# A change to a kernel

A Trainium2 kernel in raw Bass. Each change is traced through the code before it is run; then its result is given, and at the end why.

## The inputs

From the reference program:

~~~python
kernel_name = 'mk_cond_seq_d4_seqx_r4_2608f1'
~~~

The reference program's inputs, by name, type and shape:

~~~text
x: float32 [32, 64, 256]
cond_1024: float32 [32, 256]
mask_BxS_bf0: bool [32, 64]
L0_cond_w_adaln1: float32 [512, 256]
L0_cond_b_adaln1: float32 [512]
L0_cond_w_adaln2: float32 [512, 256]
L0_cond_b_adaln2: float32 [512]
L0_cond_wq: float32 [256, 256]
L0_cond_bq: float32 [256]
L0_cond_wk: float32 [256, 256]
L0_cond_bk: float32 [256]
L0_cond_wv: float32 [256, 256]
L0_cond_bv: float32 [256]
L0_cond_wo: float32 [256, 256]
L0_cond_bo: float32 [256]
L0_cond_w1: float32 [1024, 256]
L0_cond_b1: float32 [1024]
L0_cond_w2: float32 [256, 1024]
L0_cond_b2: float32 [256]
L1_cond_norm1_w: float32 [256]
L1_cond_norm1_b: float32 [256]
L1_cond_norm2_w: float32 [256]
L1_cond_norm2_b: float32 [256]
L1_cond_adaln1_W: float32 [256, 768]
L1_cond_adaln1_b: float32 [768]
L1_cond_adaln2_W: float32 [256, 768]
L1_cond_adaln2_b: float32 [768]
L1_cond_in_proj_W: float32 [256, 1024]
L1_cond_conv_w: float32 [512, 1, 4]
L1_cond_conv_b: float32 [512]
L1_cond_x_proj_W: float32 [512, 80]
L1_cond_dt_proj_W: float32 [16, 512]
L1_cond_dt_proj_b: float32 [512]
L1_cond_A_log: float32 [512, 32]
L1_cond_Dp: float32 [512]
L1_cond_out_proj_W: float32 [512, 256]
L1_cond_w1: float32 [256, 384]
L1_cond_w2: float32 [256, 384]
L1_cond_w3: float32 [384, 256]
L2_cond_Wqkv: float32 [256, 768]
L2_cond_Wproj: float32 [256, 256]
L2_cond_bproj: float32 [256]
L2_cond_W1: float32 [256, 1024]
L2_cond_b1: float32 [1024]
L2_cond_W2: float32 [1024, 256]
L2_cond_b2: float32 [256]
L2_cond_g1: float32 [256]
L2_cond_be1: float32 [256]
L2_cond_g2: float32 [256]
L2_cond_be2: float32 [256]
L2_cond_Wada: float32 [256, 1536]
L2_cond_bada: float32 [1536]
L3_cond_adaln_mamba_w: float32 [256, 768]
L3_cond_adaln_mamba_b: float32 [768]
L3_cond_adaln_mlp_w: float32 [256, 768]
L3_cond_adaln_mlp_b: float32 [768]
L3_cond_mlp_w1: float32 [256, 512]
L3_cond_mlp_w2: float32 [256, 512]
L3_cond_mlp_w3: float32 [512, 256]
L3_cond_fwd_in_w: float32 [256, 1024]
L3_cond_fwd_xproj_w: float32 [512, 640]
L3_cond_fwd_dt_bias: float32 [512]
L3_cond_fwd_A_log: float32 [512, 64]
L3_cond_fwd_D: float32 [512]
L3_cond_fwd_out_w: float32 [512, 256]
L3_cond_bwd_in_w: float32 [256, 1024]
L3_cond_bwd_xproj_w: float32 [512, 640]
L3_cond_bwd_dt_bias: float32 [512]
L3_cond_bwd_A_log: float32 [512, 64]
L3_cond_bwd_D: float32 [512]
L3_cond_bwd_out_w: float32 [512, 256]
~~~

## The kernel

This version passes the check below. Parts that the changes do not touch are left out, as marked.

~~~python
import itertools
from contextlib import ExitStack
import numpy as np
import concourse.bass as bass
from concourse import mybir
P = 128
D = 256
KC = D // P
BATCH, SEQ = 32, 64
TOKENS = BATCH * SEQ
T = 512
NBLK = TOKENS // T
BB = T // SEQ
PAIRS = BB // 2
TT = T // P
HEADS, HD = 16, 16
HPC = P // HD
MLP = 1024
DI = 512
DC = DI // P
# ... lines 21 to 81 left out
def pipe_jobs3(r):
# ... lines 83 to 108 left out
        jobs += [(f"dt{j}", DC, 3) for j in range(DC)] + [("bc", DC, 3 if closes(r) else 9)]
    if closes(r):
        jobs += [("down0", DC, 5)]
    if head:
        jobs += [("bt", 1, 3)] + [(f"dtx{t}", 1, 3) for t in range(TT)]
    return jobs
def pipe_jobs1(r):
    head, tail = r < RUNS - 1, r >= 2 and r % 2 == 0
    first, gated = r % 2 == 1 and head, r >= 3 and r % 2 == 1 or r == RUNS
    norms = tail or r % 2 == 1 and r > 0
    jobs = [(f"down{c}", MLP // P, 3) for c in range(KC)] if r == 0 else []
    if tail:
        jobs += [(f"ytb{j}", 1, 3) for j in range(DC)] + [(f"out{c}", DC, 3) for c in range(KC)]
    if norms:
        jobs += [("mean", KC, 3 if gated or tail and head else 10)]
    if head and r % 2 == 0:
        jobs += [("bc", DC, 3)]
    if r == RUNS:
        jobs += [("var", KC, 10)]
    if gated:
        jobs += [(f"gate{j}", KC, 3) for j in range(HIDDEN1)]
    if r < RUNS and norms:
        jobs += [("var", KC, 3 if tail or gated and not first else 16)]
    if gated and not first:
        jobs += [(f"up{j}", KC, 3) for j in range(HIDDEN1)]
    if first:
        jobs += [(f"in{j}", KC, 7 if r < 0 else 10) for j in range(DC - 1)] + [("in3", KC, 15 if gated else 12), ("bc", DC, 3)]
        jobs += [(f"up{j}", KC, 3) for j in range(HIDDEN1)] if gated else []
    if head:
        jobs += [(f"dt{j}", 1, 4) for j in range(DC)]
    if gated:
        jobs += [("down0", HIDDEN1, 3), ("down1", HIDDEN1, 8)]
    elif head and r % 2:
        jobs[-1] = ("dt3", 1, 16)
    if 0 <= r and r % 2 == 0 and head:
        jobs += [(f"z{j}", KC, 3) for j in range(DC)]
    if head:
        jobs += [("bt", 1, 3)] + [(f"dtx{t}", 1, 3) for t in range(TT)]
    return jobs
class Plan:
    def __init__(self, jobs, stride, start, end):
        self.at, t, self.stride = {}, 0, stride
        for name, pieces, gap in jobs:
            apart = HELD_APART if stride == 2 and pieces == MLP // P else stride
            self.at[name] = (t, pieces, apart)
            t += (pieces - 1) * apart + 1 + gap
        self.start = start
        self.spread = min((end - start) / t, 1.3)
    def piece(self, name, k):
        return self.start + int((self.at[name][0] + k * self.at[name][2]) * self.spread)
    def read(self, name, later):
        return self.piece(name, self.at[name][1] - 1) + later
class Pipe:
    def __init__(self, states, together, jobs, stride, starts):
        self.states, self.together, self.jobs = states, together, jobs
        self.steps = states * DC
        self.scans = RUNS * self.steps
# ... lines 166 to 177 stand in the diff
        head, tail = r < RUNS - 1, r >= 2 and r % 2 == 0
        first, gated = r % 2 == 1 and head, r >= 3 and r % 2 == 1 or r == RUNS
        norms = tail or r % 2 == 1 and r > 0
        pe += [f"{job[0]}@{r}" for job in pipe_jobs1(r)]
        a, v, g = [], [], []
        if r == 0:
            v += ["end0", "end1"]
        if 0 <= r < RUNS and r % 2 == 0:
            g += ["skip0", "skip1"]
        if tail:
            a += ["yt"]
            v += ["yt"] + [f"ytb{j}" for j in range(DC)] + ["out0", "x0", "out1", "x1"]
        if head and r % 2 == 0:
            a += ["silu_x"]
        if norms:
            a += ["square"] if not (first and gated) else []
            v += ["mean", "normed"]
            g += ["skip0", "skip1", "scaled", "h"] if r == 1 else ["scaled", "skip0", "h", "skip1"] if r % 2 else ["scaled", "h"]
        if head and r % 2 == 0:
            a += ["bc"]
        if r == RUNS:
            a += ["var", "rstd"]
        ups = [f"up{j}" for j in range(HIDDEN1)] if gated else []
        if gated:
            a += ["gate0", "square", "gate1", "gate2"] if first else [f"gate{j}" for j in range(HIDDEN1)] + ["silu_g"]
        if not first:
            v += ups
        if r < RUNS and norms:
            a += ["var", "rstd"]
        if first:
            v += [f"{d}{j}_{i}" for j in range(DC) for d, i in CONVOLVE] + ups if r >= 0 else [
                f"{d}{j}_{i}" for d in ("conv", "back") for j in range(DC) for i in range(1, 4)]
            g += [f"back{j}_{i}" for j in range(DC) for i in (2, 3)] if r >= 0 else []
            taps = [f"{n}{j}" for j in range(DC) for n in ("raw", "near", "far")] if r >= 0 else []
            a += [] if r >= 0 else [f"{n}{j}" for j in range(DC) for n in ("base", "mirror")]
            a += (["silu_g"] if gated else []) + taps[:9] + ["silu_x"] + taps[9:] + ["bc"]
        if head:
            a += ["softplus"]
            v += [f"dt{j}" for j in range(DC)]
            g += ["product0", "product1"]
        if gated:
            v += ["down0", "end0", "down1", "end1"]
        if 0 <= r and r % 2 == 0 and head:
            v += [f"z{j}" for j in range(DC)]
        if head:
            a += ["bt", "dtx0", "dtx1"] + (["silu_z"] if 0 <= r and r % 2 == 0 else [])
            v += ["dtx2", "dtx3"]
        for to, names in ((act, a), (dve, v), (pool, g)):
            to += [f"{n}@{r}" for n in names]
    return pe, act, dve, pool
def pipe_steps3():
    pe, act, dve, pool = [], [], [], []
    for r in range(-1, RUNS):
        run, head = 0 <= r < RUNS, r < RUNS - 1
        pe += [f"{job[0]}@{r}" for job in pipe_jobs3(r)]
        a, v, g = [], [], []
        if r == 0:
# ... lines 235 to 362 left out
def build(nc, a, out, c_rows):
# ... lines 364 to 367 left out
    with ctx:
# ... lines 369 to 381 left out
        IDENT = sb("ident", [P, P])
# ... lines 383 to 391 left out
        PS = ctx.enter_context(nc.psum_tensor("psum", [P, 8, T], f32))
# ... lines 393 to 424 left out
        YT1 = lambda r: region(WORK, 19456, TT, DI) if r < RUNS else region(WC, 6720, TT, DI)
# ... lines 426 to 429 left out
        AHEAD = {
            1: dict(dt=(region(WORK, 7168, DC, T), region(WA, 4096, DC, T)),
                    dtx=(region(WORK, 9216, TT, DI), region(WA, 2048, TT, DI)),
# ... lines 433 to 439 left out
                    b=[region(WC, 14912 + 128 * i, TT, 32) for i in range(2)],
# ... lines 441 to 446 left out
        YT3 = region(WA, 4096, TT, DI)
# ... lines 448 to 452 left out
        HALF = [slice(0, T // 2), slice(T // 2, T)]
# ... lines 454 to 457 left out
        AHEAD[3] = dict(
            dt=(region(WORK, 5120, DC, T), region(WORK, 7168, DC, T)),
            dtx=(region(WORK, 9216, TT, DI), region(WA, 2048, TT, DI)),
# ... lines 461 to 466 left out
            b=[region(WORK, 20480 + 256 * i, TT, 64) for i in range(2)],
# ... lines 468 to 472 left out
        most = PIPES[3].states
        diagonals = nc.dram_tensor("b_diagonals", (P * (most * P + 1),), f32, kind="Internal").ap()
        on_diagonal = diagonals.rearrange("(t x) -> t x", t=P)[:, 0:most * P].rearrange(
            "t (n c) -> t n c", c=P)[:, :, 0:1]
        squares = diagonals[0:P * most * P].rearrange("(t n c) -> t n c", n=most, c=P)
        NIL = region(WC, 14400, T)
        def by_chunk(ap):
            return ap.rearrange("p (t j) -> p j t", j=DC)
        mx = sb("row_max", [P, HEADS])
        inverse = sb("row_inverse", [P, PAIRS, HEADS])
        WQKVO = region(WA, 0, KC, 4 * D)
        W1A, W2A = region(WA, 2048, KC, MLP), region(WA, 4096, MLP // P, D)
        W1 = dict(inp=region(WC, 0, KC, 2 * DI), bc=region(WC, 2048, DC, 80), dt=region(WC, 2368, DI),
                  out=region(WC, 2880, DC, D))
        WM1 = dict(w1=region(WC, 3904, KC, 384), w2=region(WC, 4672, KC, 384), w3=region(WC, 5440, HIDDEN1, D))
        W3 = dict(x=region(WC, 0, KC, DI), dt=region(WC, 1024, DC, DI), bc=region(WC, 3072, DC, P),
                  z=region(WC, 3584, KC, DI), out=region(WC, 4608, DC, D))
        WM3 = dict(w1=region(WC, 6656, KC, 512), w2=region(WC, 7680, KC, 512), w3=region(WC, 8704, 4, D))
        ADA, at = {}, 0
        for s in SITES:
            if s["w"] not in ADA:
                n = a[s["w"]].shape[1]
                if s is SITES[SITES_AHEAD]:
                    at = 11264
                ADA[s["w"]] = region(WC, at, KC, n)
                at += KC * n
        def vec(name, c):
            return ZERO[:, 0:1] if name is None else VEC[:, VCOL[name] + c:VCOL[name] + c + 1]
        dma_cond, dma_small, dma_mask, dma_out = sem("dma_cond"), sem("dma_small"), sem("dma_mask"), sem("dma_out")
        dma_qkv, dma_mlp0, dma_rates = sem("dma_qkv0"), sem("dma_mlp0"), sem("dma_rates")
        dma_x = [sem(f"dma_x{b}") for b in range(NBLK)]
        dma_ada = {name: sem(f"dma_{name}") for name in ADA}
        dma_w = {l: sem(f"dma_weights{l}") for l in (1, 2, 3)}
        const_ready = sem("const_ready")
        cond_silu_ready = sem("cond_silu_ready")
        mods_psum = sem("mods_psum")
        mods_done = sem("mods_done")
        mods_copied = sem("mods_copied")
        vbd_zeroed = sem("vbd_zeroed")
        rank_zeroed = sem("rank_zeroed")
        steps = {l: {e: Steps(sem(f"{e}_steps{l}"), n)
                     for e, n in zip(("pe", "act", "dve", "pool"), attention_steps(ATTN[l]["gated"]))} for l in ATTN}
        pipe = {l: {e: Steps(sem(f"{e}_pipe{l}"), n) for e, n in zip(("pe", "act", "dve", "pool"), n4)}
                for l, n4 in ((1, pipe_steps1()), (3, pipe_steps3()))}
        END1 = pipe[1]["dve"].lead(f"end1@{RUNS}")
        dma_wx, dma_wz, dma_wo = (sem(f"dma_weights3_{n}") for n in ("x", "z", "out"))
        nil_made, dma_nil = sem("nil_made"), sem("dma_nil")
        diagonal_out = {l: sem(f"diagonal_out{l}") for l in (1, 3)}
        diagonal_loaded = {l: [sem(f"diagonal_loaded{l}_slot{s}") for s in range(2)] for l in (1, 3)}
        crow_out = {l: sem(f"crow_out{l}") for l in (1, 3)}
        c_loaded = {l: [sem(f"c_loaded{l}_slot{s}") for s in range(2)] for l in (1, 3)}
        scan_sems = {l: {n: sem(f"{n}{l}") for n in (
            "scaled_ready",
            "fourth_ready",
            "input_ready",
            "decay_ready",
            "state_ready",
            "prod_ready",
            "sum_done",
            "skip_added",
            "zeroed",
        )} for l in (1, 3)}
        block = ctx.enter_context(nc.Block())
        @block.sync
        def _(sp):
            def load(dst, src, s):
                sp.dma_start(dst, src).then_inc(s, 16)
            kp = "(k p) n -> p k n"
            def ada(name):
                load(ADA[name], a[name].rearrange(kp, p=P), dma_ada[name])
            def x_block(b):
                load(X[:, :, b * T:(b + 1) * T], a["x_t"].rearrange(kp, p=P)[:, :, b * T:(b + 1) * T], dma_x[b])
            x_block(0)
            load(COND[:, :, :], a["cond_t"].rearrange(kp, p=P), dma_cond)
            load(VEC[:, :], a["vectors"], dma_cond)
            ada("L0_cond_w_adaln1")
            for i, n in ((1, "wk"), (0, "wq"), (2, "wv"), (3, "wo")):
                load(WQKVO[:, :, i * D:(i + 1) * D], a[f"L0_cond_{n}"].rearrange(kp, p=P), dma_qkv)
            load(IDENT[:, :], a["ident"], dma_small)
            load(HMASK[:, :], a["head_mask"], dma_small)
            ada("L0_cond_w_adaln2")
            x_block(1)
            mask = a["mask"].rearrange("(p r) m -> r p m", r=2)
            for r in range(2):
                load(KEYU8[64 * r:64 * r + 64, :, :],
                     mask[r].unsqueeze(0).broadcast_to([64, BATCH // 2, SEQ]), dma_mask)
            for name in ADA:
                if not name.startswith("L0"):
                    ada(name)
            load(W1A, a["L0_cond_w1"].rearrange(kp, p=P), dma_mlp0)
            load(W2A, a["L0_cond_w2"].rearrange(kp, p=P), dma_mlp0)
            for b in range(2, NBLK):
                x_block(b)
            load(A1[:, :, :], a["L1_cond_A_log"].rearrange(kp, p=P), dma_rates)
            sp.wait_ge(nil_made, 1)
            sp.dma_start(squares.rearrange("t (a n) c -> t a (n c)", n=TT),
                         NIL.unsqueeze(1).broadcast_to([P, most // TT, T])).then_inc(dma_nil, 16)
            sp.wait_ge(rank_zeroed, 1)
            xp = a["L1_cond_x_proj_W"].rearrange(kp, p=P)
            load(W1["inp"], a["L1_cond_in_proj_W"].rearrange(kp, p=P), dma_w[1])
            load(W1["bc"], xp, dma_w[1])
            load(W1["dt"][0:16, :], a["L1_cond_dt_proj_W"], dma_w[1])
            load(W1["out"], a["L1_cond_out_proj_W"].rearrange(kp, p=P), dma_w[1])
            for n in ("w1", "w2", "w3"):
                load(WM1[n], a[f"L1_cond_{n}"].rearrange(kp, p=P), dma_w[1])
            def c_row(l, r, rows):
                sp.wait_ge(pipe[l]["act"].semaphore, pipe[l]["act"].lead(f"bc@{r - 1}"))
                sp.dma_start(c_rows[r % 2, 0:PIPES[l].states, :], rows).then_inc(crow_out[l], 16)
            def spread_c(l, p):
                r, i = divmod(p, PIPES[l].states // 2)
                if i == 0:
                    sp.wait_ge(crow_out[l], 16 * (r + 1))
                if p >= 2:
                    sp.wait_ge(scan_sems[l]["prod_ready"], 2 * p - 2)
                sp.dma_start(AHEAD[l]["c"][:, p % 2, :, :],
                             c_rows[r % 2, 2 * i:2 * i + 2, :].unsqueeze(0).broadcast_to([P, 2, T])
                             ).then_inc(c_loaded[l][p % 2], 16)
            def store_diagonals(l, r):
                per_slot = PIPES[l].states // 4 - MADE_HERE // 2
                sp.wait_ge(pipe[l]["act"].semaphore, pipe[l]["act"].lead(f"bt@{r - 1}"))
# ... lines 593 to 595 left out
                sp.dma_start(on_diagonal[:, 0:PIPES[l].states, :],
                             AHEAD[l]["b"][r % 2][:, SCALED, :].unsqueeze(2),
                             allow_slow_non_contiguous=True).then_inc(diagonal_out[l], 16)
            def load_diagonals(l, p):
                r, i = divmod(p, PIPES[l].states // 2)
# ... lines 601 to 610 left out
            for p in range(RUNS * PIPES[1].states // 2):
                r, i = divmod(p, PIPES[1].states // 2)
# ... lines 613 to 616 left out
                if i == PIPES[1].states // 2 - 1 and r + 1 < RUNS:
                    store_diagonals(1, r + 1)
            sp.wait_ge(scan_sems[1]["prod_ready"], RUNS * PIPES[1].states)
# ... lines 620 to 653 left out
            for p in range(RUNS * PIPES[3].states // 2):
                r, i = divmod(p, PIPES[3].states // 2)
# ... lines 656 to 676 left out
                if i == PIPES[3].states // 2 - 1 and r + 1 < RUNS:
                    store_diagonals(3, r + 1)
            for i in range(2):
                after("dve", f"end_{i}")
                last = slice((NBLK - 1) * T + i * T // 2, (NBLK - 1) * T + (i + 1) * T // 2)
# ... lines 682 to 685 left out
        def _(pe):
            def pipeline(l):
                pl, st, ss, buf = PIPES[l], pipe[l], scan_sems[l], AHEAD[l]
                mine = st["pe"]
                pe.wait_ge(dma_w[l], 16 * NW[l])
                def made(engine, name):
                    pe.wait_ge(st[engine].semaphore, st[engine].lead(name))
                reader = {}
                def claim(bank, *readers):
                    for engine, name in reader.get(bank, ()):
# ... lines 696 to 704 left out
                def jobs_of(r):
                    plan, banks = pl.plans[r], itertools.cycle((0, 1, 2, 3) if r < 0 else (7,) if r < RUNS else (5, 6, 7))
                    def product(name, readers, weights, moving, ready=None, rows=P):
                        bank = next(banks)
                        for k in range(len(moving)):
# ... lines 710 to 714 left out
                            last = nc.tensor.matmul(PS[0:rows, bank, :], weights[k], moving[k],
                                                    start=(k == 0), stop=(k == len(moving) - 1))
                        last.then_inc(mine.sem(f"{name}@{r}"), 1)
                    def turn(name, readers, ready, blocks, width=P, rows=P):
# ... lines 719 to 722 left out
                        for i, ap in enumerate(blocks):
                            last = nc.tensor.transpose(PS[:, bank, i * width:(i + 1) * width], ap,
                                                       IDENT[0:rows, 0:rows])
                        last.then_inc(mine.sem(f"{name}@{r}"), 1)
                    return product, turn, lambda engine, name: (engine, f"{name}@{r}")
                def chunk(w, j):
                    return [w[:, k, j * P:(j + 1) * P] for k in range(w.shape[1])]
                def tail(r, product, turn, by, yt, w, loaded=None):
# ... lines 731 to 733 left out
                    def gated(k):
                        if k == 0 and loaded:
                            loaded()
                        made("dve", f"ytb{TT - 1}@{r}")
                    for i in range(TT):
                        yield from turn(f"ytb{i}", [by("dve", f"ytb{i}")], sums_copied,
# ... lines 740 to 749 left out
                def scaled_inputs(r, turn, by):
                    for t in range(TT):
                        yield from turn(f"dtx{t}", [by("act" if t < 2 else "dve", f"dtx{t}")],
                                        lambda: made("pool", f"product{t // 2}@{r}"),
                                        [buf["soft"](r)[:, j, t * P:(t + 1) * P] for j in range(DC)])
                def beside1(r):
                    product, turn, by = jobs_of(r)
                    head, ends = r < RUNS - 1, r >= 2 and r % 2 == 0
                    norm1, gated = r % 2 == 1 and head, r >= 3 and r % 2 == 1 or r == RUNS
                    norms = ends or r % 2 == 1 and r > 0
# ... lines 760 to 768 left out
                    if ends:
                        yield from tail(r, product, turn, by, YT1(r), W1["out"])
                    if norms:
                        yield from mean(r, product, by, nb, first(lambda: made("dve", f"x1@{r}")) if ends else None)
# ... lines 773 to 810 left out
                    if head:
                        yield from turn("bt", [by("act", "bt")], lambda: made("act", f"bc@{r}"),
                                        [XDBL[0:80, t * P:(t + 1) * P] for t in range(TT)], 80, 80)
                        yield from scaled_inputs(r, turn, by)
                def beside3(r):
                    product, turn, by = jobs_of(r)
# ... lines 817 to 833 left out
                    if r >= 1:
                        yield from tail(r, product, turn, by, YT3, W3["out"],
# ... lines 836 to 874 left out
                    if head:
                        yield from turn("bt", [by("act", "bt")], lambda: made("act", f"bc@{r}"),
                                        [BCROW[0:64, t * P:(t + 1) * P] for t in range(TT)], 64, 64)
                        yield from scaled_inputs(r, turn, by)
# ... lines 879 to 886 left out
                def finish():
# ... lines 888 to 895 left out
                                last = nc.tensor.matmul(PS[:, banks[g // n], at:at + T // 2], weights[k], moving[k],
                                                        start=(k == 0), stop=(k == len(moving) - 1))
                        last.then_inc(mine.sem(name), 1)
                    def average(name, bank, reads, of):
                        products(name, (bank,), reads, [([MEAN[:, :]] * KC, of)])
                    for i in range(2):
                        made("act", f"yt_{i}")
                        made("dve", f"yt_{i}")
                        for bank in (4 + 2 * i, 5 + 2 * i):
                            claim(bank, ("dve", f"ytb_{i}"))
                        for t in (2 * i, 2 * i + 1):
                            for k in range(DC):
                                last = nc.tensor.transpose(PS[:, 4 + t, k * P:(k + 1) * P],
                                                           YT3[:, t, k * P:(k + 1) * P], IDENT[:, :])
                        last.then_inc(mine.sem(f"ytb_{i}"), 1)
                    pe.wait_ge(dma_wo, 16 * (RUNS - 1))
                    for i in range(2):
                        made("dve", f"ytb_{i}")
                        products(f"out_{i}", (i,), [("dve", f"x_{i}")],
                                 [(chunk(W3["out"], c), [YG[:, k, HALF[i]] for k in range(DC)]) for c in range(KC)])
                    for i in range(2):
                        made("dve", f"x_{i}")
                        average(f"mean_{i}", 2 + i, [("dve", f"mean_{i}")],
                                [X[:, k, b + i * T // 2:b + (i + 1) * T // 2] for k in range(KC)])
                    for i in range(2):
                        made("act", f"square_{i}")
                        average(f"var_{i}", 4 + i, [("act", f"var_{i}")], [SQ_L[:, k, HALF[i]] for k in range(KC)])
                    for name, w, banks, reader in (("gate", "w1", ((6, 7), (0, 1)), ("act", "silu_g")),
                                                   ("up", "w2", ((2, 3), (4, 5)), ("dve", "up"))):
                        for i in range(2):
                            made("pool", f"h_{i}")
                            products(f"{name}_{i}", banks[i], [(reader[0], f"{reader[1]}_{i}")],
                                     [(chunk(WM3[w], j), [H3[:, k, HALF[i]] for k in range(KC)]) for j in range(DC)])
                    for i in range(2):
                        made("dve", f"up_{i}")
                        products(f"down_{i}", (6 + i,), [("dve", f"end_{i}")],
                                 [(chunk(WM3["w3"], c), [GLU_L[:, k, HALF[i]] for k in range(DC)]) for c in range(KC)])
                def scan_input(q):
                    s, j = divmod(q, DC)
                    r, n = divmod(s, pl.states)
                    bank = 4 + q % LOOKAHEAD
                    if j == 0:
                        if n == 0:
                            made("dve", f"dtx3@{r - 1}")
                        pe.wait_ge(ss["scaled_ready"], s + 1)
                        if n >= 2 * MADE_HERE and n % 2 == 0:
                            pe.wait_ge(diagonal_loaded[l][n // 2 % 2],
                                       16 * (r * (pl.states // 4 - MADE_HERE // 2) + n // 4 - MADE_HERE // 2 + 1))
                    if q >= LOOKAHEAD:
                        pe.wait_ge(ss["state_ready"], q - LOOKAHEAD + 1)
                    scaled = TT if buf["whole"](s) else SCALED
                    if j == 0 and buf["by_pool"](s):
                        pe.wait_ge(ss["fourth_ready"], len([k for k in range(s + 1) if buf["by_pool"](k)]))
                    if scaled == SCALED:
                        nc.tensor.matmul(PS[:, bank, SCALED * P:T], buf["dtx"][r % 2][:, SCALED, j * P:(j + 1) * P],
                                         buf["diagonal"][:, s // 2 % 2, s % 2, :], start=True, stop=True)
                    for t in range(scaled):
# ... lines 953 to 984 stand in the diff
                    pe.wait_ge(steps[l - 1]["act"].semaphore, steps[l - 1]["act"].lead(f"gelu{MLP // P - 1}@{NBLK}"))
                else:
                    pe.wait_ge(steps[l - 1]["dve"].semaphore, steps[l - 1]["dve"].lead(f"end1@{NBLK}"))
                pe.wait_ge(mods_done, len(SITES))
                work = beside(0)
                at = next(work)
                while at < 0:
                    at = next(work)
# ... lines 993 to 1004 stand in the diff
                        while at is not None and (at <= step or step == pl.steps - 1):
                            at = next(work, None)
                yield "tail"
                if l == 3:
                    finish()
                else:
                    yield from beside(RUNS)
                yield
            def attention(l, following, preceding=None):
                st = steps[l]
                mine = st["pe"]
                def made(engine, name):
                    pe.wait_ge(st[engine].semaphore, st[engine].lead(name))
                reader = {}
                def claim(bank, *readers):
                    for semaphore, count in reader.get(bank, ()):
                        pe.wait_ge(semaphore, count)
                    reader[bank] = readers
                def site_sums(s, bank, at=0, kinds=(SCALE, SHIFT, GATE)):
                    site = SITES[s]
                    if s < SITES_AHEAD:
                        claim(bank, (mods_copied, s - 1) if s in FIRST_SITES else (mods_done, s + 1))
                    pe.wait_ge(dma_ada[site["w"]], 16)
                    for kind, first in enumerate((site["scale"], site["shift"], site["gate"])):
                        if first is None or kind not in kinds:
                            continue
                        for c in range(KC):
                            o = at + (kind * KC + c) * BATCH
                            for k in range(KC):
                                last = nc.tensor.matmul(
                                    PS[:, bank, o:o + BATCH], ADA[site["w"]][:, k, (first + c) * P:(first + c + 1) * P],
                                    (CSILU if site["silu"] else COND)[:, k, :], start=(k == 0), stop=(k == KC - 1))
                    if kinds[-1] == GATE:
                        last.then_inc(mods_psum, 1)
                def stay_warm(n):
                    for _ in range(n):
                        nc.tensor.matmul(PS[:, 7, 0:P], MEAN[:, :], MEAN[:, :], start=True, stop=True)
                if l == 0:
                    pe.wait_ge(const_ready, 1)
                    stay_warm(WARMING[0])
                for i in range(-1 if l == 0 else 0, NBLK + 1):
                    now, mlp, nxt = 0 <= i < NBLK, i >= 1, i < NBLK
                    def by(engine, name):
                        return st[engine].semaphore, st[engine].lead(f"{name}@{i}")
                    def ahead(second, last):
                        name = second if l == 0 else last
                        while i == NBLK and name and pipe[l + 1]["pe"].next < pipe[l + 1]["pe"].place[f"{name}@-1"]:
                            next(following)
                    def behind(name):
                        while l == 2 and i == 0 and pipe[1]["pe"].next < pipe[1]["pe"].place[f"{name}@{RUNS}"]:
                            next(preceding)
                    def product(name, bank, reads, weights, moving, ready=None):
                        claim(bank, reads)
                        for k in range(len(moving)):
                            if ready:
                                ready(k)
                            last = nc.tensor.matmul(PS[:, bank, :], weights[k], moving[k],
# ... lines 1062 to 1069 left out
                    def values(half, bank):
                        wv = WQKVO[:, :, 2 * D:3 * D].rearrange("p k (h r d) -> p k h r d", r=2, d=HD)
                        claim(bank, by("act", f"v{half}"))
                        for j in range(BB // 2):
                            o = (half * BB // 2 + j) * SEQ
# ... lines 1075 to 1080 left out
                        last.then_inc(mine.sem(f"v{half}@{i}"), 1)
                    def score(p):
# ... lines 1083 to 1085 left out
                        half = HPC // 2 * SEQ
                        for c in range(KC):
                            for r in range(2):
                                o = (2 * p + r) * SEQ
                                for g in range(2):
                                    rows = slice(64 * g, 64 * g + 64)
                                    last = nc.tensor.matmul(
                                        PS[64 * r:64 * r + 64, g, c * half:(c + 1) * half], Q[rows, c, o:o + SEQ],
                                        KBD[rows, p % 2, c, r, :], start=True, stop=True,
                                        tile_position=(64 * g, 64 * r))
                        last.then_inc(mine.sem(f"score{p}@{i}"), 1)
                    def turn(p):
# ... lines 1098 to 1100 left out
                        for h in range(HEADS // 2):
                            last = nc.tensor.transpose(
                                PS[:, 2 + h // 4, (h % 4) * P:(h % 4 + 1) * P],
                                S[:, p, 2 * h:2 * h + 2, :].rearrange("p h m -> p (h m)"), IDENT[:, :])
                        last.then_inc(mine.sem(f"tr{p}@{i}"), 1)
                    def attend(p):
# ... lines 1107 to 1110 left out
                        for h in range(HEADS // 2):
                            q4 = 32 * (h % 4)
                            made_as = h // 2 % 2 * 4 + h // 4 * 2 + h % 2
                            for r in range(2):
                                o = (h // 4) * P + r * SEQ
                                last = nc.tensor.matmul(
# ... lines 1117 to 1119 left out
                                    tile_position=(0, q4))
# ... lines 1121 to 1127 left out
                    def down(c, half):
                        if i == NBLK and l in HELD:
                            return
                        if half == 0:
                            claim(5 + c, by("dve", f"end{c}"))
                        for k in range(4 * half, 4 * half + 4):
# ... lines 1134 to 1137 left out
                        if half:
# ... lines 1139 to 1212 left out
                    if now:
                        score(2)
                        turn(0)
# ... lines 1216 to 1227 left out
                    if now:
                        turn(1)
# ... lines 1230 to 1232 left out
                    if now:
                        attend(1)
                        turn(2)
                    if mlp:
                        down(0, 1)
                    if now:
                        attend(2)
                        turn(3)
# ... lines 1241 to 1260 left out
        def _(act):
# ... lines 1262 to 1269 left out
            def pipeline(l):
                pl, st, ss, buf = PIPES[l], pipe[l], scan_sems[l], AHEAD[l]
                mine = st["act"]
                def made(engine, name):
                    act.wait_ge(st[engine].semaphore, st[engine].lead(name))
# ... lines 1275 to 1278 left out
                def copy_sums(r, yt, done):
                    yield 6
                    made("pe", f"dtx3@{r - 2}")
                    act.wait_ge(ss["sum_done"], r * pl.states)
# ... lines 1283 to 1317 left out
                def beside1(r):
                    plan, bank, done = jobs_of(r)
                    head, ends = r < RUNS - 1, r >= 2 and r % 2 == 0
                    norm1, gated = r % 2 == 1 and head, r >= 3 and r % 2 == 1 or r == RUNS
                    norms = ends or r % 2 == 1 and r > 0
# ... lines 1323 to 1362 left out
                    def added():
                        act.wait_ge(ss["skip_added"], r + 1)
# ... lines 1365 to 1367 left out
                    if ends:
# ... lines 1369 to 1399 left out
                    if head:
# ... lines 1401 to 1406 left out
                        f(buf["b"][(r + 1) % 2], bank["bt"][:, 0:TT * 80].rearrange(
                            "p (t n) -> p t n", t=TT)[:, :, 16:48], ACT.Copy).then_inc(done("bt"), 1)
# ... lines 1409 to 1411 left out
                def beside3(r):
# ... lines 1413 to 1420 left out
                    def gates(*chunks):
                        for j in chunks:
                            yield plan.read(f"z{j}", 1)
                            if r >= 1:
                                made("dve", f"ytb{TT - 1}@{r}")
# ... lines 1426 to 1454 left out
                    if head:
# ... lines 1456 to 1471 left out
                        f(buf["b"][(r + 1) % 2], bank["bt"][:, 0:TT * 64].rearrange("p (t n) -> p t n", t=TT),
# ... lines 1473 to 1481 left out
                def finish():
# ... lines 1483 to 1486 left out
                    act.wait_ge(ss["sum_done"], RUNS * pl.states)
# ... lines 1488 to 1501 left out
                def decay_of(q):
                    s, j = divmod(q, DC)
                    r, n = divmod(s, pl.states)
# ... lines 1505 to 1510 left out
                    if q >= DECAYS[l]:
                        act.wait_ge(ss["state_ready"], q - DECAYS[l] + 1)
# ... lines 1513 to 1515 left out
                    f(seqs[:, :, lo:lo + SEQ - 1], dts[:, :, lo:lo + SEQ - 1], ACT.Exp,
                      scale=rate).then_inc(ss["decay_ready"], 1)
                def scale_input(s, t):
                    r, n = divmod(s, pl.states)
                    if t == 0 and s >= INPUTS:
                        act.wait_ge(ss["input_ready"], (s - INPUTS + 1) * DC)
# ... lines 1522 to 1527 left out
                    scaled = TT if buf["whole"](s) else SCALED
                    loaded = n >= 2 * MADE_HERE or scaled == TT
                    if buf["by_pool"](s):
                        scaled = SCALED
                    if n < INPUTS and t == SCALED and scaled == TT:
                        made("dve", f"dtx3@{r - 1}")
                    if t < scaled:
                        last = f(buf["scaled"][s % INPUTS][t], buf["dtx"][r % 2][:, t, :], ACT.Copy, scale=weight)
                        if t == scaled - 1 and loaded:
                            last.then_inc(ss["scaled_ready"], 1)
                    elif not loaded:
                        f(buf["diagonal"][:, s // 2 % 2, s % 2, :], IDENT[:, :], ACT.Copy,
                          scale=weight).then_inc(ss["scaled_ready"], 1)
# ... lines 1541 to 1547 left out
                for q in range(-PREPARE, pl.scans):
# ... lines 1549 to 1552 left out
                    if q >= 0:
                        r, step = divmod(q, pl.steps)
                        if step == 0:
                            work = beside(r)
                            at = next(work)
                        while at is not None and (at <= step or step == pl.steps - 1):
# ... lines 1559 to 1565 left out
            def attention(l, following, preceding=None):
# ... lines 1567 to 1569 left out
                for i in range(-1 if l == 0 else 0, NBLK + 1):
                    now, mlp, nxt = 0 <= i < NBLK, i >= 1, i < NBLK
                    def made(engine, name):
                        act.wait_ge(st[engine].semaphore, st[engine].lead(f"{name}@{i}"))
# ... lines 1574 to 1596 left out
                    def values(half, bank):
                        made("pe", f"v{half}")
                        for r in range(2):
                            last = f(VBD[64 * r:64 * r + 64, half * 4:half * 4 + 4, :, r, :],
                                     PS[64 * r:64 * r + 64, bank, :].rearrange(
                                         "p (b h d) -> p b h d", b=4, h=HEADS // 2), ACT.Copy)
                        last.then_inc(done(f"v{half}"), 1)
# ... lines 1604 to 1700 left out
        def _(dve):
# ... lines 1702 to 1706 left out
            def pipeline(l):
                pl, st, ss, buf = PIPES[l], pipe[l], scan_sems[l], AHEAD[l]
                mine = st["dve"]
                def made(engine, name):
                    dve.wait_ge(st[engine].semaphore, st[engine].lead(name))
# ... lines 1712 to 1717 left out
                def zero_first(q):
                    col = SEQ - 1 if q // pl.steps % 2 else 0
                    v.memset(by_sequence(buf["decay"][q % DECAYS[l]])[:, :, col:col + 1], 0.0).then_inc(ss["zeroed"], 1)
# ... lines 1721 to 1729 left out
                def tail(r, plan, bank, done, yt, z, z_made, b, between=()):
                    yield 9
                    made("pe", f"dtx3@{r - 2}")
                    dve.wait_ge(ss["sum_done"], r * pl.states)
# ... lines 1734 to 1737 left out
                    for i in range(TT):
# ... lines 1739 to 1743 left out
                        tokens = slice(i * P, (i + 1) * P)
# ... lines 1745 to 1760 left out
                def rectify(r, plan, bank, done, bias):
                    for j in range(DC):
                        yield plan.read(f"dt{j}", 3)
                        made("pe", f"dt{j}@{r}")
                        if l == 1 and j == 0 and r >= 0:
                            dve.wait_ge(ss["skip_added"], r + 1)
# ... lines 1767 to 1773 left out
                def convolve(r, plan, bank, done, j):
# ... lines 1775 to 1780 left out
                    for i, (d, shift) in enumerate(CONVOLVE):
# ... lines 1782 to 1792 left out
                        before = {("back", 1): f"conv{j}_0", ("conv", 1): f"back{j}_1"}
                        made("dve", before.get((d, shift), f"{d}{j}_{shift - 1}") + f"@{r}")
                        inside = slice(0, SEQ - shift) if d == "back" else slice(shift, SEQ)
# ... lines 1796 to 1813 left out
                def beside1(r):
                    plan, bank, done = jobs_of(r)
                    head, ends = r < RUNS - 1, r >= 2 and r % 2 == 0
                    norm1, mlp = r % 2 == 1 and head, r >= 3 and r % 2 == 1 or r == RUNS
                    norms = ends or r % 2 == 1 and r > 0
# ... lines 1819 to 1826 left out
                    if ends:
# ... lines 1828 to 1850 left out
                    if 0 <= r and r % 2 == 0 and head:
                        for j in range(DC):
                            yield plan.read(f"z{j}", 3)
                            made("pe", f"z{j}@{r}")
                            if r >= 2:
                                made("dve", f"ytb{TT - 1}@{r}")
# ... lines 1857 to 1910 left out
                def finish():
# ... lines 1912 to 1918 left out
                    def residual(name, total, i, bank, site):
                        made("pe", f"{name}_{i}")
                        seqs = slice(b * BB + i * BB // 2, b * BB + (i + 1) * BB // 2)
# ... lines 1922 to 1927 left out
                    dve.wait_ge(ss["sum_done"], RUNS * pl.states)
# ... lines 1929 to 1931 left out
                    for i in range(2):
                        made("pe", f"ytb_{i}")
                        for t in (2 * i, 2 * i + 1):
                            tokens = slice(t * P, (t + 1) * P)
# ... lines 1936 to 1963 left out
                for q in range(pl.scans):
                    s, j = divmod(q, DC)
                    r, step = divmod(q, pl.steps)
                    dve.wait_ge(ss["input_ready"], q + 1)
                    dve.wait_ge(ss["decay_ready"], q + 1)
                    if j == 0 and s >= RING:
                        dve.wait_ge(ss["sum_done"], s - RING + 1)
                    if step < DECAYS[l]:
                        dve.wait_ge(ss["zeroed"], r * DECAYS[l] + step + 1)
                    along = slice(None, None, -1) if r % 2 else slice(None)
                    v.tensor_tensor_scan(buf["ring"][s % RING][:, along, j], buf["decay"][q % DECAYS[l]][:, along],
                                         PS[:, 4 + q % LOOKAHEAD, along], 0.0, ALU.mult,
                                         ALU.add).then_inc(ss["state_ready"], 1)
                    soon = q + DECAYS[l] - 1
                    if q > 0 and soon < pl.scans and soon % pl.steps < DECAYS[l]:
                        dve.wait_ge(ss["state_ready"], q)
                        zero_first(soon)
                    if step == 0:
                        work = beside(r)
                        at = next(work, None)
                    while at is not None and (at <= step or step == pl.steps - 1):
# ... lines 1985 to 2031 left out
                    def made(engine, name, at=i):
                        dve.wait_ge(st[engine].semaphore, st[engine].lead(f"{name}@{at}"))
# ... lines 2034 to 2195 left out
        def _(pool):
# ... lines 2197 to 2204 left out
            def pipeline(l):
                pl, st, ss, buf = PIPES[l], pipe[l], scan_sems[l], AHEAD[l]
                mine = st["pool"]
                def made(engine, name):
                    pool.wait_ge(st[engine].semaphore, st[engine].lead(name))
# ... lines 2210 to 2215 left out
                def skip(r, done, halves=(0, 1), first=4):
                    at = VCOL["L1_cond_Dp" if l == 1 else f"L3_cond_{DIRS[r % 2]}D"]
                    for i in halves:
# ... lines 2219 to 2221 left out
                        if l == 1 and r == 0:
                            made("pe", f"dtx{TT - 1}@{r - 1}")
                        to = skip_at(l, r)[:, 2 * i:2 * i + 2, :].rearrange("p j t -> p (j t)")
                        g.tensor_tensor(by_chunk(to), buf["xs"][:, :, HALF[i]],
                                        VEC[:, at:at + DC].unsqueeze(2).broadcast_to([P, DC, T // 2]),
                                        ALU.mult).then_inc(done(f"skip{i}"), 1)
# ... lines 2228 to 2253 left out
                def beside1(r):
                    plan, head, ends = pl.plans[r], r < RUNS - 1, r >= 2 and r % 2 == 0
# ... lines 2256 to 2259 left out
                    if 0 <= r < RUNS and r % 2 == 0:
                        yield from skip(r, done)
                    if norm1:
                        if r == 1:
                            yield from skip(r, done)
                        yield from norm(r, plan, done, 2 if head else 4, H, nb, f"z3@{r - 1}" if r > 0 else None,
                                        between=skip(r, done, (0,), 13) if r > 1 else ())
                        if r > 1:
                            yield from skip(r, done, (1,), 17)
                    if ends:
# ... lines 2270 to 2285 left out
                def beside3(r):
# ... lines 2287 to 2290 left out
                    if run:
                        yield from skip(r, done)
# ... lines 2293 to 2315 left out
                def fourth_chunk(s):
                    r, n = divmod(s, pl.states)
# ... lines 2318 to 2320 left out
                    if s >= INPUTS:
                        pool.wait_ge(ss["input_ready"], (s - INPUTS + 1) * DC)
                    g.tensor_tensor(buf["scaled"][s % INPUTS][SCALED], buf["dtx"][r % 2][:, SCALED, :],
                                    buf["b"][r % 2][:, SCALED, n:n + 1].broadcast_to([P, DI]),
                                    ALU.mult).then_inc(ss["fourth_ready"], 1)
# ... lines 2326 to 2333 left out
                for s in range(RUNS * pl.states):
                    if s % 2 == 0:
                        pool.wait_ge(c_loaded[l][s // 2 % 2], 16 * (s // 4 + 1))
                    pool.wait_ge(ss["state_ready"], s * DC + DC)
                    if s + INPUTS < RUNS * pl.states and buf["by_pool"](s + INPUTS):
# ... lines 2339 to 2341 left out
                    g.tensor_tensor(state, state, row.unsqueeze(2).broadcast_to([P, T, DC]),
                                    ALU.mult).then_inc(ss["prod_ready"], 1)
                    r, n = divmod(s, pl.states)
# ... lines 2345 to 2347 left out
                    while at is not None and (at <= DC * (n + 1) or n == pl.states - 1):
# ... lines 2349 to 2364 left out
                    def made(engine, name):
                        pool.wait_ge(st[engine].semaphore, st[engine].lead(f"{name}@{i}"))
# ... lines 2367 to 2414 left out
def kernel(**inputs):
# ... lines 2416 to 2423 left out
    columns = [arrays[n].reshape(c, P).T for n, c in VECTORS]
    columns.append(arrays["L1_cond_conv_w"].reshape(DC, P, 4).transpose(1, 0, 2).reshape(P, DC * 4))
# ... lines 2426 to 2439 left out
~~~

## The check

Each version is built for the chip and then run in the instruction-level simulator with its race detector on. The run must end, and the outputs must be finite and agree with the reference within bounds. A version can fail by a data race, a semaphore race, a deadlock, NaN or inf, wrong values, a read of memory that it has not written, or a refusal by the build. The simulator fills memory that was never written with NaN and refuses most reads of bytes that still belong to an earlier tile.

## Change 1, to the kernel above

~~~diff
--- before.py
+++ after.py
@@ -166,12 +166,11 @@
         self.plans = {r: Plan(jobs(r), stride, starts(r), self.steps - 18) for r in range(-1, RUNS + 1)}
         self.adds = {}
         for s in range(RUNS * states):
-            for j in range(DC):
-                step = s * DC + (10 if s % (states * together) == 0 else 9) + j
-                self.adds.setdefault(step, []).append((s, j))
+            step = s * DC + (11 if s % (states * together) == 0 else 10)
+            self.adds.setdefault(step, []).append(s)
 PIPES = {1: Pipe(32, 2, pipe_jobs1, 1, lambda r: 2 if r % 2 else 12 if r >= 2 else -IN_GAP),
          3: Pipe(64, 1, pipe_jobs3, 2, lambda r: 2 if r >= 3 and r % 2 else 13 if r >= 1 else 3 if r < 0 else 3 - 4 * IN_GAP)}
-SKIPS = {1: ((17, 19, 21, 23), (43, 51, 59, 67)), 3: ((17, 19, 21, 23), (17, 19, 21, 23))}
+SKIPS = {1: (22, 66), 3: (22, 22)}
 def pipe_steps1():
     pe, act, dve, pool = [], [], [], []
     for r in range(-1, RUNS + 1):
@@ -953,32 +952,34 @@
                         last = nc.tensor.transpose(PS[:, bank, t * P:(t + 1) * P],
                                                    buf["scaled"][s % INPUTS][t][:, j * P:(j + 1) * P], IDENT[:, :])
                     last.then_inc(ss["input_ready"], 1)
-                def add_up(s, i):
+                def turn_by_rows(flat, begins, ends):
+                    half = P // 2
+                    for turn in range(TT):
+                        for k in range(DC):
+                            for g in range(2):
+                                bank = (turn + 2 * g) % TT
+                                at, rows = (bank * DC + k) * P, slice(g * half, g * half + half)
+                                opens, closes_it = turn < 2 and k == 0, turn >= 2 and k == DC - 1
+                                last = nc.tensor.matmul(PS[:, bank, k * P + g * half:k * P + g * half + half],
+                                                        flat[rows, at:at + P], IDENT[rows, rows],
+                                                        start=begins and opens, stop=ends and closes_it,
+                                                        is_transpose=True, skip_group_check=True,
+                                                        tile_position=(g * half, 0))
+                    return last
+                def add_up(s):
                     r, n = divmod(s, pl.states)
                     begins, ends = s % (pl.states * pl.together) == 0, (s + 1) % (pl.states * pl.together) == 0
-                    if begins and i == 0 and r >= 1:
+                    if begins and r >= 1:
                         made("act", f"yt@{r}")
                         made("dve", f"yt@{r}")
-                    if i == 0:
-                        pe.wait_ge(ss["prod_ready"], s + 1)
+                    pe.wait_ge(ss["prod_ready"], s + 1)
                     flat = buf["ring"][s % RING].rearrange("p t j -> p (t j)")
-                    for k in range(DC):
-                        at = (i * DC + k) * P
-                        last = nc.tensor.matmul(PS[:, i, k * P:(k + 1) * P], flat[:, at:at + P], IDENT[:, :],
-                                                start=begins and k == 0, stop=ends and k == DC - 1,
-                                                is_transpose=True, skip_group_check=True)
-                    if i == TT - 1:
-                        last.then_inc(ss["sum_done"], 1)
-                def add_skip(r, i):
-                    made("pool", f"skip{i // 2}@{r}")
+                    turn_by_rows(flat, begins, ends).then_inc(ss["sum_done"], 1)
+                def add_skip(r):
+                    for i in range(2):
+                        made("pool", f"skip{i}@{r}")
                     flat = skip_at(l, r).rearrange("p j t -> p (j t)")
-                    for k in range(DC):
-                        at = (i * DC + k) * P
-                        last = nc.tensor.matmul(PS[:, i, k * P:(k + 1) * P], flat[:, at:at + P],
-                                                IDENT[:, :], start=False, stop=False, is_transpose=True,
-                                                skip_group_check=True)
-                    if i == TT - 1:
-                        last.then_inc(ss["skip_added"], 1)
+                    turn_by_rows(flat, False, False).then_inc(ss["skip_added"], 1)
                 yield from beside(-1)
                 yield
                 if l - 1 in HELD:
@@ -993,12 +994,12 @@
                 for q in range(-LOOKAHEAD, max(pl.adds) + 1):
                     if q + LOOKAHEAD < pl.scans:
                         scan_input(q + LOOKAHEAD)
-                    for s, j in pl.adds.get(q, ()):
-                        add_up(s, j)
+                    for s in pl.adds.get(q, ()):
+                        add_up(s)
                     if 0 <= q < pl.scans:
                         r, step = divmod(q, pl.steps)
-                        if step in SKIPS[l][r % 2]:
-                            add_skip(r, SKIPS[l][r % 2].index(step))
+                        if step == SKIPS[l][r % 2]:
+                            add_skip(r)
                         if step == 0 and r > 0:
                             work = beside(r)
                             at = next(work)
~~~

### Trace

1. The diff, in order.
   - `Pipe.adds`: four entries `(s, j)` per state at steps 9–12 (10–13 at a group's start) become one entry `s` at step 10 (11 at a start).
   - `SKIPS`: tuples of four steps become single steps, 22/66 for pipe 1 and 22/22 for pipe 3.
   - `turn_by_rows` is new: it writes PSUM banks 0–3 in 64-row halves, from `flat` and `IDENT`.
   - `add_up(s)` and `add_skip(r)` lose `i`; each increments once, `sum_done` or `skip_added`.
   - The PE loop calls them without an index.

2. Operands. `flat[rows, at:at + P]` is 64 partitions by 128 columns, starting at partition 0 or 64. `IDENT[rows, rows]` is the diagonal 64×64 block, an identity for both halves. The product is [128, 64], and the target `PS[:, bank, k*P+g*half : +half]` is [128, 64]. `tile_position=(g*half, 0)` matches SBUF start 0 or 64 and PSUM start 0, as the Trainium skill (TensorE: Matmul & The Clock Gate) requires. `score` already passes with 64-row tile positions, and "bt" transposes a partial block with `IDENT[0:rows, 0:rows]`. Shapes and starts agree.

3. Coverage, by hand. `bank = (turn + 2g) % 4`:
   - turn 0: g0 bank 0, g1 bank 2
   - turn 1: g0 bank 1, g1 bank 3
   - turn 2: g0 bank 2, g1 bank 0
   - turn 3: g0 bank 3, g1 bank 1

   Each bank gets both halves, for k = 0..3. For bank 2, k = 1, `at` = (2·4+1)·128 = 1152, the same slice the removed code used for i = 2, k = 1. Half g lands at columns 128 + 64g. Together the halves rebuild the old [128, 128] block. The last is bank 3, k = 3: `at` = 1920, ending at 2048 = T·DC. Nothing goes out of bounds.

4. Does the start flag clear a half already written? `opens` is true only for turn < 2 and k == 0: bank 0 by g0, bank 2 by g1, bank 1 by g0, bank 3 by g1. Each bank starts exactly once, on its first matmul. In bank 2, g1 with k = 0 clears the bank's bits and writes columns 64–127; k = 1..3 then find clear bits and overwrite. In turn 2, g0 writes columns 0–63 and the rest with start False, again on clear bits. All outputs span 128 partitions, so all four quadrants are cleared. The columns are disjoint, which is the idiom the skill's PSUM page allows. The transpose is fp32, so the page's rule that narrow transposes never accumulate does not bite. Later states find every bit set and add. `closes_it` falls on the last matmul of each bank: turns 2–3, k = 3.

5. `add_skip` passes `begins=False, ends=False`, so it only accumulates. Pipe 1, even r: the group opens at step 11 and the skip is at 22. Odd r continues the same group (`together` 2), with the skip at 66 of 128. Pipe 3: opening at 11, skip at 22 of 256. All fall inside an open group, so values stay complete.

6. Row tiles in one bank. The Trainium skill (PSUM) says different row tiles may not access one PSUM bank at the same time and that software must see to it. Is there an adjacent pair? Within a turn g0 and g1 alternate on banks two apart: 0/2, 1/3, 2/0, 3/1. Bank 2 passes from g1 (last at turn 0, k = 3) to g0 (turn 2, k = 0) with the eight matmuls of turn 1 between. Bank 0 passes from g0 to g1 across the same turn, and banks 1 and 3 pass between g0 and g1 across turn 2. From one call to the next: bank 0 ends in turn 2 with g1 and opens in the next turn 0 with g0; turn 3 lies between. No semaphore separates the accesses inside a call. The TensorE page states that matmuls start and end in program order, and four matmuls on each row group stand between the conflicting accesses, so the later write has to follow at least those on its own rows. Two such writes do not run together. A detector that demanded a semaphore there would object; the printed code does not settle that.

7. One increment for the whole call: `turn_by_rows` returns the matmul of turn 3, k = 3, g = 1. Could a g0 write still be in flight when `sum_done` rises? The TensorE page calls one increment on the last tile's matmul sound, as completion follows program order. `score` also increments once after four tile positions. The suspicion closes.

8. Counts. `sum_done` still rises once per state and `skip_added` once per run, so `r * pl.states`, `s - RING + 1` and `r + 1` keep their meaning.

9. Waits and order. `prod_ready >= s + 1` was taken at the first quarter and still precedes every read of the ring slot. `yt@r` of ScalarE and VectorE precedes the first write of a new group, covering all four banks before any is touched. Both `skip0` and `skip1` are now waited on before either half is read; the old code took them per `i // 2`. For r = 0 no `yt` wait existed, and the product wait stands behind scans that depend on `dtx3@-1`; the first addition moves from step 10 to 11, though bank 3 is now touched at 11 rather than 13, still behind that same product.

10. Deadlock. At step 4s+10 the PE needs state s, whose four scans need inputs up to 4s+3, issued long before. `sum_done` for state s now comes at queue step 10 instead of 12 (11 instead of 13 at a start), so the ring's reuse by VectorE is released no later. The skip's waits: even runs needed `skip1` at 21, now 22; odd runs needed it at 59, now 66. `skip_added` arrives at 22/66 instead of 23/67, so `rectify` and `added` are not held longer. At step 11 ScalarE and VectorE have reached their sum copies (yields 6 and 9); these depend on `sum_done` of the previous run, issued before. No cycle appears.

11. Loop end. `max(pl.adds)` is now 4·s_last + 10, above `pl.scans - 1` = 4·s_last + 3, so every scan and addition is visited. The printed uses of `pl.adds` and `SKIPS` are all updated.

12. Weighing. Values, flags, counts and waits hold. The riskiest access is g0 writing bank 2 in turn 2 after g1 wrote it in turn 0, closed by `bank = (turn + 2 * g) % TT`, which puts a full turn between. What remains is a strict bank check on row tiles, or a build objection to a row-tiled transpose. The forecast is a pass, with a bank conflict as the main alternative.

Verdict before the run: it passes the check (chance of passing: 66 in 100).

### Result

The version failed with a data race.

~~~text
PsumBankConflict: PSUM bank conflict (core 0): PE WRITE(psum) and the earlier PE WRITE(psum) both use PSUM bank 2, partitions 0-31, and nothing orders them: the earlier instruction is PE instruction #1044 and engine PE is only synchronized with PE instructions through #1023. PSUM collision: two Tensor Engine matmuls from different row tiles (stationary operands at SBUF partitions 64 and 0, tiling mode 64x128) write the same PSUM bank quadrant (partitions 0-127 and 0-127) without ordering. The PE array runs different row tiles of one tiling mode concurrently; on trn2 this is NRT error 1004 (PSUM_COLLISION) at 4 or more fp32 columns per matmul and silently wrong sums at 1-2 columns.
Prior Instruction I-3155 :  PE Matmult out=[dt.float32@psum_set+1472:[[4096, 128], [1, 64]]] in=[dt.float32@ident_set+8256:[[128, 64], [1, 64]], dt.float32@work_set+1388928:[[21504, 64], [1, 128]]] start_tensor_calc=False stop_tensor_calc=False is_transpose=True tile_size=(64, 128) tile_position=(64, 0) 
Current Instruction I-3164 :  PE Matmult out=[dt.float32@psum_set+1024:[[4096, 128], [1, 64]]] in=[dt.float32@ident_set:[[128, 64], [1, 64]], dt.float32@work_set+12288:[[21504, 64], [1, 128]]] start_tensor_calc=False stop_tensor_calc=False is_transpose=True tile_size=(64, 128) tile_position=(0, 0) 
~~~

## Trying a fix

Step 6 named this hand-over: I-3155 is bank 2's last `g=1` write of turn 0, I-3164 its first `g=0` write of turn 2, eight matmuls apart. Queue order does not separate row tiles; completion waits must, both inside a call and between calls.

~~~diff
--- before.py
+++ after.py
@@ -530,4 +530,5 @@
             "sum_done",
             "skip_added",
+            "rows_turned",
             "zeroed",
         )} for l in (1, 3)}
@@ -953,7 +954,12 @@
                                                    buf["scaled"][s % INPUTS][t][:, j * P:(j + 1) * P], IDENT[:, :])
                     last.then_inc(ss["input_ready"], 1)
-                def turn_by_rows(flat, begins, ends):
-                    half = P // 2
+                turned = []
+                def turn_by_rows(flat, begins, ends, done, count):
+                    half, before = P // 2, 2 * len(turned)
+                    if turned:
+                        pe.wait_ge(*turned[-1])
                     for turn in range(TT):
+                        if turn >= 2:
+                            pe.wait_ge(ss["rows_turned"], before + turn - 1)
                         for k in range(DC):
                             for g in range(2):
@@ -966,5 +972,8 @@
                                                         is_transpose=True, skip_group_check=True,
                                                         tile_position=(g * half, 0))
-                    return last
+                        if turn < 2:
+                            last.then_inc(ss["rows_turned"], 1)
+                    last.then_inc(ss[done], 1)
+                    turned.append((ss[done], count))
                 def add_up(s):
                     r, n = divmod(s, pl.states)
@@ -975,10 +984,10 @@
                     pe.wait_ge(ss["prod_ready"], s + 1)
                     flat = buf["ring"][s % RING].rearrange("p t j -> p (t j)")
-                    turn_by_rows(flat, begins, ends).then_inc(ss["sum_done"], 1)
+                    turn_by_rows(flat, begins, ends, "sum_done", s + 1)
                 def add_skip(r):
                     for i in range(2):
                         made("pool", f"skip{i}@{r}")
                     flat = skip_at(l, r).rearrange("p j t -> p (j t)")
-                    turn_by_rows(flat, False, False).then_inc(ss["skip_added"], 1)
+                    turn_by_rows(flat, False, False, "skip_added", r + 1)
                 yield from beside(-1)
                 yield
~~~

Turn 2 waits for turn 0 and turn 3 for turn 1, and each call first waits for the final increment of the call before it, whether `sum_done` or `skip_added`. Every awaited increment is issued earlier, so no cycle arises. `rows_turned` rises twice per call. New risks are two more semaphores, a conflict with banks' earlier users, or wrong sums from row-tiled transposes that the first fault hid. A pass is the likelier result. Chance of passing: 80 in 100.

The patched version passed the check.

The run confirms that the patch clears the race; the patched version was not run on a chip. It cures the fault: turns 2 and 3 wait for the completion of turns 0 and 1, and the row tiles stay. The wait on `turned[-1]` was not tested alone. It asks for slightly more than needed, since turn 0 then waits for the preceding call's turn 3 as well as its turn 2, and it gives up overlap between adjacent calls.

## Why change 1 failed

The rule that decides the case is in the Trainium skill (PSUM): different row tiles may not access one bank at the same time, and software must order them. Before the change each transpose read all 128 rows of `flat` and `IDENT[:, :]`, so these additions passed no bank between row tiles and queue order was enough for them.

The chip's outcome for this pair is not shown here: the skill measures collisions for row tiles in one bank, but also says matmuls start and end in program order, and the failing version was not run on a chip.

The trace in hindsight. Step 6 went wrong. It found the exact bank and pair, cited the row-tile rule, then closed it with "Two such writes do not run together", from program order and distance. Start and end in order do not exclude overlap: the TensorE page shows tiles that start about 4 ns apart running concurrently. The same step conceded that "A detector that demanded a semaphore there would object", yet step 12 wrote that "Values, flags, counts and waits hold", called the bank 2 access closed by a full turn between, and forecast a pass. The waits did not hold, and the distance did not close it.

Steps 2 and 7 leaned on `score` without noting what protects it: it writes `PS[64 * r:64 * r + 64, g, ...]` with `tile_position=(64 * g, 64 * r)`, so within a call each row tile has its own bank. `turn_by_rows` has both row tiles visit every bank with no PE wait inside the call. That contrast, with the skill's demand that software order them, was enough before the run. Step 7's single final increment may serve the consumers, but does nothing for order inside the call. The call-to-call pair in step 6 was closed the same way; the patched version adds a wait there.

To carry over. When a change splits PE work into row tiles, list which row tile writes each PSUM bank and quadrant; where one passes from one row tile to another of the same tiling mode, look for a semaphore wait or an explicit drain that covers the completion of the earlier write, and do not accept issue order or intervening matmuls in its place.
